# A change to a kernel

A Trainium2 kernel in raw Bass. Each change is traced through the code before it is run; then its result is given, and at the end why.

## The inputs

From the reference program:

~~~python
kernel_name = 'mk_flamingo_gated_d2_seqx_r4_555cb6'
~~~

The reference program's inputs, by name, type and shape:

~~~text
x: float32 [1, 2048, 256]
ctx_768: float32 [1, 1601, 192]
g_xattn: float32 [2]
g_ffn: float32 [2]
L0_xattn_Wq: float32 [256, 256]
L0_xattn_bq: float32 [256]
L0_xattn_Wkv: float32 [512, 192]
L0_xattn_bkv: float32 [512]
L0_xattn_Wo: float32 [256, 256]
L0_xattn_bo: float32 [256]
L0_ffn_gate_w: float32 [8, 256]
L0_ffn_shared_gate: float32 [512, 256]
L0_ffn_shared_up: float32 [512, 256]
L0_ffn_shared_down: float32 [256, 512]
L0_ffn_r_gate: float32 [8, 512, 256]
L0_ffn_r_up: float32 [8, 512, 256]
L0_ffn_r_down: float32 [8, 256, 512]
L1_xattn_Wq: float32 [256, 256]
L1_xattn_bq: float32 [256]
L1_xattn_Wk: float32 [192, 256]
L1_xattn_bk: float32 [256]
L1_xattn_Wv: float32 [192, 256]
L1_xattn_bv: float32 [256]
L1_xattn_W1: float32 [256, 512]
L1_xattn_b1: float32 [512]
L1_xattn_W2: float32 [512, 256]
L1_xattn_b2: float32 [256]
L1_ffn_Wg: float32 [256, 8]
L1_ffn_bg: float32 [8]
L1_ffn_W1: float32 [8, 256, 512]
L1_ffn_b1: float32 [8, 512]
L1_ffn_W2: float32 [8, 512, 256]
L1_ffn_b2: float32 [8, 256]
L1_ffn_gamma: float32 [256]
L1_ffn_beta: float32 [256]
~~~

## The kernel

This version passes the check below. Parts that the changes do not touch are left out, as marked.

~~~python
from contextlib import ExitStack
import concourse.bass as bass
from concourse import mybir
F32 = mybir.dt.float32
BF16 = mybir.dt.bfloat16
I32 = mybir.dt.int32
U32 = mybir.dt.uint32
ALU = mybir.AluOpType
ACT = mybir.ActivationFunctionType
AX = mybir.AxisListType
P = 128
S, D = 2048, 256
M, C = 1601, 192
# ... lines 14 to 19 stand in the diff
NC = -(-M // P)
MP = NC * P
CH = C // 2
QB = 512
NB = S // QB
TB = QB // P
HG = 4
NG = H // HG
# ... lines 28 to 31 left out
SHIFT = 3
# ... lines 33 to 43 left out
class Layer:
    def __init__(self, n):
        self.n = n
        self.mlp = n == 1
        self.top = n + 1
        self.slots = self.top * NT
        self.tiles = self.slots + E - 1
        self.tiles += 1 - self.tiles % 2
        self.experts = E + (n == 0)
def build(nc, a, out):
    ctx = ExitStack()
    with ctx:
        def sb(name, shape, dt=F32):
            return ctx.enter_context(nc.sbuf_tensor(name, shape, dt))
        layers = [Layer(0), Layer(1)]
# ... lines 59 to 69 stand in the diff
        ones = sb("ones", [P, P])
        head_sum = sb("head_sum", [P, H])
        head_rows = sb("head_rows", [P, H], BF16)
# ... lines 73 to 102 left out
        work = sb("work", [P, 5632])
        def view(region, at, shape, dt=F32):
            n = 1
            for s in shape:
                n *= s
            words = n if dt != BF16 else n // 2
            v = region[:, at:at + words]
            if dt != F32:
                v = v.bitcast(dt)
            if len(shape) == 2:
                v = v.rearrange("p (a b) -> p a b", b=shape[1])
            elif len(shape) == 3:
                v = v.rearrange("p (a b c) -> p a b c", b=shape[1], c=shape[2])
            return v, at + words
        q2, at = view(arena, 0, [H, QB], BF16)
        k2, at = view(arena, at, [H, MP], BF16)
        v_aug, at = view(arena, at, [NC, H, VW])
        PROBS = at
        probs, at = [None] * RING, PROBS
# ... lines 122 to 125 left out
        at = PROBS
# ... lines 127 to 132 left out
        at = 0
# ... lines 134 to 136 left out
        rest, at = view(work, at, [KD, QB])
        squares, at = view(work, at, [2, KD, QB], BF16)
        at = 0
# ... lines 140 to 143 left out
        pv_sb, at = view(work, at, [QB])
        sums, at = view(work, at, [QB])
        o_norm, at = view(work, at, [2, QB])
        oT, at = view(work, at, [KD, QB])
        hidT, at = view(work, at, [4, QB])
        y_tmp, at = view(work, at, [2 * D])
        G = KD * F
        g_shared, at = view(arena, 0, [KD, F])
        u_shared, at = view(arena, at, [KD, F])
        d_shared, at = view(arena, at, [4, D])
        w_gate, w_up, w_down, at = [None] * 2, None, None, 3 * G
        w_gate[0], at = view(arena, at, [E, KD, F])
        w_up, at = view(arena, at, [E, KD, F])
# ... lines 157 to 159 left out
        eb2, at = view(arena, at, [E, D])
        sh_hT, at = view(arena, PROBS, [4, QB])
        sh_act, at = view(arena, at, [2, QB])
        sh_y, at = view(arena, at, [2, D])
        squares1 = [view(arena, end_down, [KD, KB], BF16)[0],
                    view(w1[:, :, :].rearrange("p k n -> p (k n)"), 0, [KD, KB], BF16)[0]]
        got = [view(arena, i * PROBS, [NT, D])[0] for i in range(2)]
        flat = lambda t: t.rearrange("p a b -> p (a b)")
        halves = lambda t: [t[:, k, :] for k in range(KD)]
        rxT = [[halves(t) for t in (hidT[:, 0:KD, :], hidT[:, KD:2 * KD, :], w1[:, :, :],
                                    flat(w2[:, :, :]).rearrange("p (k q) -> p k q", q=QB))],
               [[view(arena, PROBS + 4 * 2 * QB, [QB])[0], y_tmp]] * NB]
        at = 0
        rows_in = [None] * 2
        rowsT = [None] * 2
        act_g = [None] * 2
        hT = [None] * 2
# ... lines 177 to 183 stand in the diff
            rows_out[i], at = view(work, at, [D])
        for i in range(2):
            w_now[i][0], _ = view(arena, i * G, [KD, F])
        w_now[0][1], _ = view(arena, 2 * G, [KD, F])
        w_now[1][1], at = view(work, at, [KD, F])
        at = 2 * KD * QB
        part1 = [[None] * 3, [None] * 3]
        for i in range(2):
            for j in range(3):
                part1[i][j], at = view(work, at, [KD, KB], BF16)
        full1, rest1 = [None] * 2, None
        full1[0], at = view(work, at, [KD, KB])
        full1[1], _ = view(work, 0, [KD, KB])
        rest1, _ = view(work, KD * QB, [KD, KB])
        TS = 2 * NT
        lg = sb("lg", [P, NT, E])
        mx = sb("mx", [P, NT, 8])
        ix = sb("ix", [P, NT, 8], U32)
        ixf = sb("ixf", [P, NT, 8])
# ... lines 203 to 209 stand in the diff
        slotf = sb("slotf", [P, TS])
        slot = sb("slot", [P, TS], U32)
        tilef = sb("tilef", [P, 48])
# ... lines 213 to 216 left out
        def sem(name):
            if name not in sems:
                sems[name] = nc.alloc_semaphore(name)
            return sems[name]
# ... lines 221 to 224 left out
        class Chain:
            def __init__(self, eng, name):
                self.eng, self.sem, self.n = eng, sem(name), 0
            def __call__(self, ins):
                self.n += 1
                ins.then_inc(self.sem, 1)
                self.eng.wait_ge(self.sem, self.n)
# ... lines 232 to 239 left out
        s_zero, s_set, s_pads = keep("zero_set"), keep("consts_set"), keep("context_padded")
        s_gate, s_sz, s_id, s_head = keep("gates_in"), keep("shift_zeroed"), keep("identity_set"), keep("head_rows_set")
        s_wk, s_wv, s_wq, s_kin = ([keep(f"{w}_in{l}") for l in range(2)] for w in ("wk", "wv", "wq", "k2"))
# ... lines 243 to 267 left out
        def load_k2(eng, l, g, done):
            rows = k_img[l].rearrange("j d h s -> (j d) h s")
            for i, kj, _, n in RUNS:
                eng.dma_start(k2[i * DH:(i + n) * DH, HG * g:HG * g + HG, :],
                              rows[kj * DH:(kj + n) * DH, HG * g:HG * g + HG, :]).then_inc(done, 16)
# ... lines 273 to 277 left out
        def project_v(c, bank):
            for ki in range(2):
                last = nc.tensor.matmul(ps[:, bank, 0:D], ctxT[0:CH + ki, ki, c * P:(c + 1) * P],
                                        wv[0:CH + ki, ki, :], start=(ki == 0), stop=(ki == 1))
            return last
        def copy_v(c, bank):
            return nc.scalar.activation(v_aug[:, c, :, 0:DH], ps[:, bank, 0:D].rearrange("p (h d) -> p h d", d=DH),
                                        ACT.Copy)
        def pad_v(chain):
            chain(nc.gpsimd.memset(v_aug[:, :, :, DH:VW], 0.0))
            chain(nc.gpsimd.memset(v_aug[:, 0:NC - 1, :, DH:DH + 1], 1.0))
            chain(nc.gpsimd.memset(v_aug[0:M - (NC - 1) * P, NC - 1, :, DH:DH + 1], 1.0))
        def ones_row(pool, n=1):
            nc.gpsimd.memset(k2[ROWS:ROWS + SHIFT, 0, :], 0.0).then_inc(s_kones, 1)
            pool.wait_ge(s_kones, 2 * n - 1)
            nc.gpsimd.memset(k2[ROWS:ROWS + SHIFT, 0, 0:M], 1.0).then_inc(s_kones, 1)
            pool.wait_ge(s_kones, 2 * n)
        def spread_ones(eng, done, n=1):
            eng.wait_ge(s_kones, 2 * n)
# ... lines 297 to 303 stand in the diff
            nc.vector.memset(ones[:, :], 1.0).then_inc(s_set, 1)
            for l in range(2):
                nc.vector.memset(norms[l][:, :], 0.0).then_inc(s_set, 1)
        def consts_pool(pool):
            chain = Chain(pool, "const_chain")
            chain(nc.gpsimd.memset(ident[:, :], 0.0))
            nc.gpsimd.affine_select(out=ident[:, :], in_=ident[:, :], compare_op=ALU.not_equal, fill=1.0,
                                    base=0, pattern=[[-1, P]], channel_multiplier=1).then_inc(s_id, 1)
            chain(nc.gpsimd.memset(below[:, :], 0.0))
            nc.gpsimd.affine_select(out=below[:, :], in_=below[:, :], compare_op=ALU.is_ge, fill=1.0,
# ... lines 314 to 319 stand in the diff
            for t in range(n):
                last = nc.vector.bn_stats(stats[:, t, :], src(t))
            step(last)
# ... lines 323 to 325 left out
            step(nc.vector.tensor_scalar(var_e[:, 0:n], mv[:, 0:n, 1], EPS, None, ALU.add))
            nc.vector.tensor_scalar(var_h[:, 0:n], var_e[:, 0:n], -0.5, None, ALU.mult)
            step(nc.vector.tensor_scalar(half_bits[:, 0:n], var_e[:, 0:n].bitcast(I32), 1, None,
# ... lines 329 to 335 stand in the diff
                                                    in1=rstd[:, 0:n], op0=ALU.add, op1=ALU.mult))
            for t in range(n):
                last = nc.vector.tensor_scalar(dst(t), src(t), mv[:, t, 0:1], rstd[:, t:t + 1], ALU.subtract,
                                               ALU.mult)
            return last
        def layer(L):
            l = L.n
            NTL, T = L.tiles, L.slots
            s_w, s_xn, s_rs, s_m1p = sem(f"attn_weights{l}"), sem(f"xn{l}"), sem(f"rest{l}"), sem(f"mid_parts{l}")
# ... lines 345 to 348 left out
            s_v, s_va, s_vz = sem(f"v_projected{l}"), sem(f"v_copied{l}"), sem(f"v_padded{l}")
# ... lines 350 to 358 left out
            def load_q2(eng, at, g, done=None):
                cols = bass.ds(at, QB)
                rows = q_img[l].rearrange("r d h s -> (r d) h s")
# ... lines 362 to 367 left out
            with nc.Block() as block:
                @block.sync
                def _(sp):
                    def store(n):
                        kind, b = items[n]
                        w = width(n)
                        sp.wait_ge(s_sp, n + 1)
                        store_parts(sp, (k_img if kind == "k" else q_img)[l], [part[n % 2][j][:, :, 0:w] for j in range(3)],
                                    slice(b * w, (b + 1) * w), kind == "q", s_po[n % 2])
                    if l == 0:
# ... lines 378 to 390 left out
                        load_wq(sp, 0)
                        for i, name in enumerate(["g_xattn", "g_ffn"]):
                            sp.dma_start(gates[:, 2 * i:2 * i + 2], spread(a[name], 2)).then_inc(s_gate, 16)
# ... lines 394 to 400 stand in the diff
                        sp.dma_start(w1[:, :, :], a["w1"].rearrange("(k p) n -> p k n", p=P)).then_inc(s_w, 16)
                        sp.dma_start(b1[:, :], a["b1"]).then_inc(s_w, 16)
                        sp.dma_start(w2[:, :, :], a["w2"].rearrange("(k p) n -> p k n", p=P)).then_inc(s_w, 16)
# ... lines 404 to 410 left out
                    for n in range(Q0):
                        store(n)
# ... lines 413 to 423 left out
                    sp.wait_ge(s_w, 16 * (5 if L.mlp else 3))
                @block.scalar
                def _(act):
# ... lines 427 to 447 left out
                    def values(cs):
                        for c in cs:
                            act.wait_ge(s_v, c + 1)
                            copy_v(c, vbank[c]).then_inc(s_va, 1)
# ... lines 452 to 481 left out
                def _(pe):
# ... lines 483 to 509 left out
                    def norm(n):
                        pe.wait_ge(s_sq, n + 1)
                        at = (4 - Q0 + n) * 4 * H
                        norm_sums(ps[:, 2, at:at + 4 * H], squares[:, n % 2, :, :], width(n) // 4).then_inc(s_nrm, 1)
                    def values(cs):
                        for c in cs:
                            if c >= 3:
                                pe.wait_ge(s_va, c - 2)
                            project_v(c, vbank[c]).then_inc(s_v, 1)
                    if l == 0:
# ... lines 520 to 530 left out
                        pe.wait_ge(s_va, 3)
# ... lines 532 to 540 left out
                        pe.wait_ge(s_va, 6)
# ... lines 542 to 554 left out
                    if l == 0:
                        pe.wait_ge(s_xtc, NB)
# ... lines 557 to 614 left out
                def _(pool):
                    if l == 0:
                        ones_row(pool)
                        consts_pool(pool)
                    for n in range(len(items)):
                        if n >= 2:
                            pool.wait_ge(s_nrm, n - 1)
                        pool.wait_ge(s_full, KD * (n + 1))
                        nc.gpsimd.tensor_tensor(squares[:, n % 2, :, 0:width(n)], full[n % 2][:, :, 0:width(n)],
                                                full[n % 2][:, :, 0:width(n)], ALU.mult).then_inc(s_sq, 1)
                        if l == 0 and n == 0:
                            pad_v(Chain(pool, "v_pad_chain"))
# ... lines 627 to 632 left out
            def keys_in(eng, groups):
                for g in groups:
                    if l == 1 and g == 0:
                        eng.wait_ge(s_kin[1], 64)
                    else:
                        eng.wait_ge(s_k2[g], 48 if g else 64)
            with nc.Block() as block:
# ... lines 640 to 642 left out
                def _(sp):
                    with asked(sp):
                        for i in range(2):
                            sp.wait_ge(s_po[i], 24 * Q0 + 96)
                        for g in range(1, NG):
                            load_k2(sp, l, g, s_ku)
                        sp.wait_ge(s_q2[0], 16 * 4)
                        def load_head(h):
                            for i, _, qj, n in RUNS:
                                sp.dma_start(q_head[i * DH:(i + n) * DH, :],
                                             q_img[l].rearrange("r d h s -> (r d) h s")
                                             [qj * DH:(qj + n) * DH, bass.ds(h, 1), :]
                                             .rearrange("p a s -> p (a s)")).then_inc(s_hq, 16)
                        def store_head(h):
                            sp.wait_ge(s_mo, h + 1)
                            for j in range(SHIFT):
                                sp.dma_start(shift_dram[l][j, bass.ds(h, 1), :]
                                             .rearrange("a (t q) -> (a t) q", q=P), max_parts[j]).then_inc(s_md, 16)
                        load_head(0)
                        store_head(0)
                        with sp.Fori(1, H) as h:
                            load_head(h)
                            store_head(h)
                        sp.wait_ge(s_md, 16 * SHIFT * H)
                        load_q2(sp, 0, 0, s_re)
                        sp.wait_ge(s_re, 16 * 4)
                @block.tensor
                def _(pe):
                    with asked(pe):
                        keys_in(pe, [0])
                        pe.wait_ge(s_ku, 48 * (NG - 1))
                        def head(h, first):
                            pe.wait_ge(s_hq, 48 if first else h * 48 + 48)
                            for t in range(NT):
                                bank = 4 * (t % 2)
                                if t >= 2:
                                    pe.wait_ge(s_mm, t - 1 if first else h * NT + t - 1)
                                for i in range(4):
                                    last = nc.tensor.matmul(
                                        ps[:, bank + i, 0:MW], q_head[0:ROWS, t * P:(t + 1) * P],
                                        k2[0:ROWS, bass.ds(h, 1), i * (MW - 1):i * (MW - 1) + MW]
                                        .rearrange("p a n -> p (a n)"), start=True, stop=True)
                                last.then_inc(s_ms, 1)
                            pe.wait_ge(s_mm, NT if first else h * NT + NT)
                            nc.tensor.transpose(ps[0:NT, 0, 0:P], top_neg, ident[:, :]).then_inc(s_mt, 1)
                            pe.wait_ge(s_mc, 1 if first else h + 1)
                        head(0, True)
                        with pe.Fori(1, H) as h:
                            head(h, False)
                @block.vector
                def _(dve):
                    with asked(dve):
                        def head(h, first):
                            for t in range(NT):
                                dve.wait_ge(s_ms, t + 1 if first else h * NT + t + 1)
                                nc.vector.tensor_reduce(top_neg[:, t:t + 1], ps[:, 4 * (t % 2):4 * (t % 2) + 4, 0:MW],
                                                        AX.XY, ALU.max, negate=True).then_inc(s_mm, 1)
                            dve.wait_ge(s_mt, 1 if first else h + 1)
                            nc.vector.tensor_copy(max_full, ps[0:NT, 0, 0:P]).then_inc(s_mc, 1)
                            dve.wait_ge(s_mc, 1 if first else h + 1)
                            if not first:
                                dve.wait_ge(s_md, h * 16 * SHIFT)
                            nc.vector.tensor_copy(max_parts[0], max_full).then_inc(s_m1, 1)
                            dve.wait_ge(s_m1, 1 if first else h + 1)
                            nc.vector.tensor_tensor(max_rest, max_full, max_parts[0], ALU.subtract).then_inc(s_m2, 1)
                            dve.wait_ge(s_m2, 1 if first else h + 1)
                            nc.vector.tensor_copy(max_parts[1], max_rest).then_inc(s_m3, 1)
                            dve.wait_ge(s_m3, 1 if first else h + 1)
                            nc.vector.tensor_tensor(max_parts[2], max_rest, max_parts[1], ALU.subtract
                                                    ).then_inc(s_mo, 1)
                        head(0, True)
                        with dve.Fori(1, H) as h:
                            head(h, False)
            s_qk, s_exp, s_pv, s_u = sem(f"scores{l}"), sem(f"exps{l}"), sem(f"pv{l}"), sem(f"pv_copied{l}")
            s_copy, s_inv = sem(f"pv_saved{l}"), sem(f"sums_inverted{l}")
            s_fill, s_ends = sem(f"list_filled{l}"), sem(f"x_normed{l}")
# ... lines 719 to 725 left out
            s_mx, s_ex, s_send, s_xs = (sem(f"tops{l}"), sem(f"top_exp{l}"), sem(f"rows_sent{l}"),
# ... lines 727 to 731 left out
            s_kr, s_km, s_kl, s_kd = (sem(f"k1_rest{l}"), sem(f"k1_mid{l}"), sem(f"k1_low{l}"),
# ... lines 733 to 748 left out
            with nc.Block() as block:
                @block.tensor
                def _(pe):
# ... lines 752 to 850 left out
                    def last_turn():
                        pe.wait_ge(s_ends, NB)
                        pe.wait_ge(s_u, NB * NG - 1)
# ... lines 854 to 856 left out
                    def last_logits():
                        pe.wait_ge(s_rc, KD)
                        logits(NB - 1, ps[:, 5, :]).then_inc(s_lg, 1)
                    def counts():
                        pe.wait_ge(s_oh, NB)
# ... lines 862 to 873 left out
                    def shared_down(b):
                        if b == 0:
                            pe.wait_ge(s_read7, use(NB, NO - 1))
# ... lines 877 to 891 left out
                    def k_norm(n):
                        pe.wait_ge(s_ks, KD * (n + 1))
                        norm_sums(ps[:, 3, n * 4 * H:(n + 1) * 4 * H], squares1[n % 2], KC).then_inc(s_kn, 1)
# ... lines 895 to 900 left out
                    else:
# ... lines 902 to 927 left out
                        pe.wait_ge(s_sy, NT)
# ... lines 929 to 935 left out
                def _(act):
                    for b in range(NB):
                        for u in range(STEPS):
# ... lines 939 to 941 left out
                            if half == 0 and b * NG * NC + w >= RING // 2:
                                act.wait_ge(s_pv, b * NG * NC + w - RING // 2 + 1)
                            nc.scalar.activation(probs[(b * STEPS + u) % RING], ps[:, buf:buf + 2, :],
                                                 ACT.Exp).then_inc(s_exp, 1)
                    def last_turn():
                        act.wait_ge(s_rt, 1)
                        for k in range(KD):
                            nc.scalar.activation(rxT[l][NB - 1][k], ps[:, 5 + k, :], ACT.Copy).then_inc(s_rc, 1)
# ... lines 950 to 969 left out
                    def k_item(n):
                        for ko in range(KD):
                            act.wait_ge(s_kp, n * KD + ko + 1)
                            if n >= 2 and ko == 0:
                                act.wait_ge(s_kl, n - 1)
                                act.wait_ge(s_kd[n % 2], 48)
# ... lines 976 to 981 left out
                    if l == 1:
                        last_turn()
                        act.wait_ge(s_mx, NB)
                        nc.scalar.activation(wts[:, 0, :], wts[:, 2, :], ACT.Exp).then_inc(s_ex, 1)
                    else:
# ... lines 987 to 996 left out
                        act.wait_ge(s_mx, NB)
# ... lines 998 to 1006 left out
                def _(dve):
# ... lines 1008 to 1011 left out
                    def group(b, g):
                        n = b * NG + g + 1
                        dve.wait_ge(s_pv, b * NG * NC + NC * (g + 1))
# ... lines 1015 to 1022 left out
                        nc.vector.tensor_tensor(o_norm[:, g % 2, :], pv_sb, sums, ALU.mult).then_inc(s_on, 1)
                        dve.drain()
                    def tail(b, now, first_group=None):
                        group(now, NG - 1)
                        k = 0
                        if L.mlp:
                            for f in range(4):
                                dve.wait_ge(s_full7, use(b, k))
                                nc.vector.tensor_scalar(hidT[:, f, :], ps[:, 7, :], b1[:, f:f + 1], 0.0,
                                                        ALU.add, ALU.max).then_inc(s_read7, 1)
                                k += 1
                        for pair in range(2):
                            dve.wait_ge(s_full7, use(b, k))
                            nc.vector.tensor_tensor(y_tmp.rearrange("p (t d) -> p t d", d=D),
                                                    ps[:, 7, :].rearrange("p (t d) -> p t d", d=D), b2[:, :, :],
                                                    ALU.add).then_inc(s_read7, 1)
                            dve.wait_ge(s_read7, use(b, k))
                            rows = x[:, now * TB + 2 * pair:now * TB + 2 * pair + 2, :]
                            nc.vector.scalar_tensor_tensor(out=rows, in0=y_tmp.rearrange("p (t d) -> p t d", d=D),
                                                           scalar=tg, in1=rows, op0=ALU.mult,
                                                           op1=ALU.add).then_inc(s_xup[pair], 1)
# ... lines 1044 to 1049 left out
                        norm_rows(step, tile(x), tile(xn)).then_inc(s_ends, 1)
# ... lines 1051 to 1054 left out
                    def route(b):
                        ts = range(b * TB, (b + 1) * TB)
                        rows = slice(b * TB, (b + 1) * TB)
# ... lines 1058 to 1062 left out
                        if l == 0:
                            last = nc.vector.tensor_copy(lg[:, rows, :], got_logits)
                        else:
                            last = nc.vector.tensor_tensor(lg[:, rows, :], got_logits,
                                                           rb[:, :].unsqueeze(1).broadcast_to([P, TB, E]), ALU.add)
                        if b < NB - 1:
                            last.then_inc(s_read7, 1)
                        step(last)
                        for t in ts:
                            last = nc.vector.max(mx[:, t, :], lg[:, t, :])
                        step(last)
                        for t in ts:
# ... lines 1075 to 1080 stand in the diff
                            for t in ts:
                                last = nc.vector.tensor_scalar(oh[:, k * NT + t, :], iota8[:, :], ixf[:, t, k:k + 1],
                                                               None, ALU.is_equal)
# ... lines 1084 to 1087 left out
                    for b in range(NB):
# ... lines 1089 to 1139 left out
                    nc.vector.tensor_copy(slot[:, 0:T], slotf[:, 0:T]).then_inc(s_slot, 1)
# ... lines 1141 to 1153 left out
                    if l == 0:
                        for b in range(GP, NB):
                            for f in range(4):
                                shared_hidden(b, f)
                            for t in range(TB):
                                n = TB * b + t
                                dve.wait_ge(s_sd, n + 1)
                                nc.vector.scalar_tensor_tensor(out=x[:, n, :], in0=ps[:, (7, 4)[n % 2], 0:D],
                                                               scalar=tgate[:, 2:3], in1=x[:, n, :], op0=ALU.mult,
                                                               op1=ALU.add).then_inc(s_sy, 1)
# ... lines 1164 to 1178 left out
                def _(sp):
# ... lines 1180 to 1188 left out
                    def over_group(g):
                        if l == 0 and g < 3:
                            src, dst = a[("sg", "su", "sd")[g]], (g_shared, u_shared, d_shared)[g]
                            sp.dma_start(dst, src.rearrange("(k p) n -> p k n", p=P)).then_inc(s_se, 16)
# ... lines 1193 to 1196 left out
                        sp.wait_ge(s_po[i], 24 * Q0 + 96)
                    for g in range(1, NG):
                        load_q2(sp, 0, g)
# ... lines 1200 to 1206 stand in the diff
                        for g in range(NG):
                            sp.wait_ge(s_qk, b * STEPS + 2 * NC * (g + 1))
                            if b < NB - 1:
                                load_q2(sp, (b + 1) * QB, g)
# ... lines 1211 to 1214 left out
                    gather_heads(NB - 1, NG - 1)
                    sp.wait_ge(s_pv, NB * NG * NC)
                    if l == 0:
# ... lines 1218 to 1226 left out
                        sp.wait_ge(s_sd, NT)
# ... lines 1228 to 1246 left out
                    sp.wait_ge(s_fill, 16)
                @block.gpsimd
                def _(pool):
                    if l == 0:
                        for b in range(GP):
                            for f in range(4):
                                n = 4 * b + f
                                pool.wait_ge(s_sa, n + 1)
                                nc.gpsimd.tensor_tensor(sh_hT[:, f, :], sh_hT[:, f, :], sh_act[:, n % 2, :], ALU.mult
                                                        ).then_inc(s_hm, 1)
                            for t in range(TB):
                                n = TB * b + t
                                pool.wait_ge(s_sy, n + 1)
                                nc.gpsimd.tensor_tensor(x[:, n, :], x[:, n, :], sh_y[:, n % 2, :], ALU.add
                                                        ).then_inc(s_sx, 1)
                    pool.wait_ge(s_slot, 1)
                    pool.wait_ge(s_fill, 16)
                    if l == 0:
                        pool.wait_ge(s_xs, 1)
# ... lines 1266 to 1272 stand in the diff
            s_t, s_tc, s_gu, s_ga, s_h = (sem(f"tile_T{l}"), sem(f"tile_Tc{l}"), sem(f"tile_gu{l}"),
# ... lines 1274 to 1299 stand in the diff
                    def expert(i):
                        if i not in number:
                            number[i] = pe.value_load(tile_e[0:1, i:i + 1], min_val=0, max_val=E - 1)
                        return number[i]
                    def turn_rows(i):
                        pe.wait_ge(s_ld[i % 2], 16 * (i // 2 + 1))
                        for k in range(KD):
                            last = nc.tensor.transpose(ps[:, i % 2, k * P:(k + 1) * P],
                                                       rows_in[i % 2][:, k * P:(k + 1) * P], ident[:, :])
# ... lines 1309 to 1322 left out
                    def down(i):
                        e = expert(i)
                        pe.wait_ge(s_h, i + 1)
                        if i >= 2:
                            pe.wait_ge(s_y, i - 1)
                        for k in range(4):
                            last = nc.tensor.matmul(ps[:, 6 + i % 2, 0:D], hT[i % 2][:, k, :],
                                                    w_down[:, bass.ds(e, 1), k, :].rearrange("p a n -> p (a n)"),
                                                    start=(k == 0), stop=(k == 3))
                        last.then_inc(s_dn, 1)
# ... lines 1333 to 1335 left out
                    for i in range(1, NTL):
                        up(i)
                        if i + 1 < NTL:
# ... lines 1339 to 1344 stand in the diff
                        e = act.value_load(tile_e[0:1, i:i + 1], min_val=0, max_val=E - 1)
                        if i >= 2:
                            act.wait_ge(s_gu, i - 1)
                        nc.scalar.activation(w_now[i % 2][0].rearrange("p k n -> p (k n)"),
                                             w_gate[l][:, bass.ds(e, 1), :, :].rearrange("p a k n -> p (a k n)"),
                                             ACT.Copy).then_inc(s_wg, 1)
                    copy_gate(0)
                    copy_gate(1)
                    for i in range(NTL):
                        if l == 0:
                            act.wait_ge(s_gu, i + 1)
                            if i >= 2:
                                act.wait_ge(s_h, i - 1)
                            nc.scalar.activation(act_g[i % 2], ps[:, 2 + 2 * (i % 2), :]
                                                 .rearrange("p (f n) -> p f n", n=P), ACT.Silu).then_inc(s_ga, 1)
                        else:
                            act.wait_ge(s_ga, i + 1)
                            if i >= 2:
                                act.wait_ge(s_dn, i - 1)
# ... lines 1364 to 1375 stand in the diff
                            if i >= 2:
                                dve.wait_ge(s_dn, i - 1)
                            nc.vector.tensor_tensor(hT[i % 2], act_g[i % 2], ps[:, 3 + 2 * (i % 2), :]
                                                    .rearrange("p (f n) -> p f n", n=P), ALU.mult).then_inc(s_h, 1)
                        else:
# ... lines 1381 to 1384 left out
                            nc.vector.tensor_tensor(act_g[i % 2], ps[:, 2 + 2 * (i % 2), :]
                                                    .rearrange("p (f n) -> p f n", n=P),
                                                    eb1[:, bass.ds(e, 1), :].rearrange("p a f -> p (a f)").unsqueeze(2)
                                                    .broadcast_to([P, 4, P]), ALU.add).then_inc(s_ga, 1)
# ... lines 1389 to 1395 left out
                    def finish(i):
                        if l == 1:
                            e = dve.value_load(tile_e[0:1, i:i + 1], min_val=0, max_val=E - 1)
                        dve.wait_ge(s_dn, i + 1)
                        if i >= 2:
                            dve.wait_ge(s_st[i % 2], 16 * (i // 2))
                        if l == 0:
                            nc.vector.tensor_copy(rows_out[i % 2], ps[:, 6 + i % 2, 0:D]).then_inc(s_y, 1)
                        else:
                            nc.vector.tensor_tensor(rows_out[i % 2], ps[:, 6 + i % 2, 0:D],
                                                    eb2[:, bass.ds(e, 1), :].rearrange("p a n -> p (a n)"), ALU.add
                                                    ).then_inc(s_y, 1)
                    copy_rows(0)
# ... lines 1409 to 1471 stand in the diff
                        nc.vector.tensor_scalar(gamma, gamma, tg, None, ALU.mult)
# ... lines 1473 to 1479 stand in the diff
                                in0=got[0][:, ts, :].rearrange("p t d -> p (t d)"), scalar=tg,
                                in1=x[:, ts, :].rearrange("p t d -> p (t d)"), op0=ALU.mult, op1=ALU.add))
                            chain(norm_rows(chain, lambda t: x[:, b * TB + t, :], lambda t: xn[:, b * TB + t, :]))
                            continue
                        for t in range(b * TB, (b + 1) * TB):
                            last = nc.vector.scalar_tensor_tensor(out=xn[:, t, :], in0=got[0][:, t, :],
                                                                  scalar=wts[:, 2, t:t + 1], in1=xn[:, t, :],
                                                                  op0=ALU.mult, op1=ALU.add)
                        chain(last)
                        for t in range(b * TB, (b + 1) * TB):
                            last = nc.vector.scalar_tensor_tensor(out=got[0][:, t, :], in0=got[1][:, t, :],
                                                                  scalar=wts[:, 1, t:t + 1], in1=xn[:, t, :],
                                                                  op0=ALU.mult, op1=ALU.add)
                        chain(last)
                        chain(norm_rows(chain, lambda t: got[0][:, b * TB + t, :], lambda t: got[0][:, b * TB + t, :]))
                        gb = gamma.unsqueeze(1).broadcast_to([P, TB, D])
                        bb = beta.unsqueeze(1).broadcast_to([P, TB, D])
# ... lines 1497 to 1502 stand in the diff
def layout(inputs, np):
    t = {k: np.asarray(v) for k, v in inputs.items()}
    kv = t["L0_xattn_Wkv"].reshape(H, 2, DH, C)
    bkv = t["L0_xattn_bkv"].reshape(H, 2, DH)
# ... lines 1507 to 1509 left out
    turn = lambda w: flat(np.swapaxes(w.reshape(w.shape[:-1] + (H, DH)), -1, -2)).reshape(w.shape)
# ... lines 1511 to 1538 left out
~~~

## The check

Each version is built for the chip and then run in the instruction-level simulator with its race detector on. The run must end, and the outputs must be finite and agree with the reference within bounds. A version can fail by a data race, a semaphore race, a deadlock, NaN or inf, wrong values, a read of memory that it has not written, or a refusal by the build. The simulator fills memory that was never written with NaN and refuses most reads of bytes that still belong to an earlier tile. The race detector takes semaphore waits and drains, with what follows from them, as order. Queue order serves between TensorE's matmuls and transposes, except in the row-tile case below; on another engine it does not order a compute instruction's write after an earlier compute instruction's read, whatever the distance. It also counts as data races, when nothing orders them, two engines on one PSUM bank and 32-partition quadrant, reads included; two matmuls from different row tiles of one tiling mode into one bank and quadrant; and two Pool instructions in which different Q7 cores both read or both write the same 16 partitions, the cores being counted from each operand's start partition. A wait on an engine's compute instruction covers its earlier compute instructions. Most reads of SBUF or PSUM bytes last written under another tensor's name are refused, padding included.

## Change 1, to the kernel above

~~~diff
--- before.py
+++ after.py
@@ -14,6 +14,7 @@
 H, DH = 16, 16
 F, E = 512, 8
 EPS = 1e-5
+DX = D + 2
 SCALE = 1.0 / DH ** 0.5
 NT = S // P
 KD = D // P
@@ -59,11 +60,14 @@
         k_img = [nc.dram_tensor(f"k_img{l}", [3, DH, H, MP], BF16).ap() for l in range(2)]
         q_img = [nc.dram_tensor(f"q_img{l}", [3, DH, H, S], BF16).ap() for l in range(2)]
         shift_dram = [nc.dram_tensor(f"shift{l}", [SHIFT, H, S], BF16).ap() for l in range(2)]
-        list_x = [nc.dram_tensor(f"list_x{l.n}", [(l.tiles + 1) * P, D], F32).ap() for l in layers]
-        list_y = [nc.dram_tensor(f"list_y{l.n}", [l.tiles * P, D], F32).ap() for l in layers]
+        list_x = [nc.dram_tensor(f"list_x{l.n}", [(l.tiles + 1) * P, DX], F32).ap() for l in layers]
+        y_tok = [nc.dram_tensor(f"y_tok{l.n}", [l.top * S, D], F32).ap() for l in layers]
         x = sb("x", [P, NT, D])
-        xn = sb("xn", [P, NT, D])
-        zero = sb("zero", [P, D])
+        xt = sb("xt", [P, NT, DX])
+        xn = xt[:, :, 0:D]
+        zero = sb("zero", [P, DX])
+        dest_f = sb("dest_f", [P, 4])
+        dest = sb("dest", [P, 4], U32)
         ctxT = sb("ctxT", [CH + 1, 2, MP])
         ident = sb("ident", [P, P])
         below = sb("below", [P, P])
@@ -177,7 +181,7 @@
         rows_out = [None] * 2
         w_now = [[None] * 2, [None] * 2]
         for i in range(2):
-            rows_in[i], at = view(work, at, [D])
+            rows_in[i], at = view(work, at, [DX])
             rowsT[i], at = view(work, at, [KD, P])
             act_g[i], at = view(work, at, [4, P])
             hT[i], at = view(work, at, [4, P])
@@ -203,7 +207,7 @@
         wts = sb("wts", [P, 3, NT])
         oh = sb("oh", [P, TS, E])
         tot = sb("tot", [P, TS, E])
-        scan = [sb(f"scan{i}", [P, TS, E]) for i in range(2)]
+        scan = [view(work, i * TS * E, [TS, E])[0] for i in range(2)]
         ends = [sb(f"ends{i}", [P, E]) for i in range(2)]
         padc = sb("padc", [P, 2, E])
         padi = sb("padi", [P, 2, E], I32)
@@ -297,7 +301,8 @@
             eng.dma_start(k2[ROWS:ROWS + SHIFT, 1:H, :],
                           k2[ROWS:ROWS + SHIFT, 0:1, :].broadcast_to([SHIFT, H - 1, MP])).then_inc(done, 16)
         def consts_dve():
-            nc.vector.memset(zero[:, :], 0.0).then_inc(s_zero, 1)
+            nc.vector.memset(zero[:, D:DX], float(2 * S))
+            nc.vector.memset(zero[:, 0:D], 0.0).then_inc(s_zero, 1)
             nc.vector.memset(ctxT[0:CH, :, M:MP], 0.0)
             nc.vector.memset(ctxT[CH:CH + 1, 1, 0:M], 1.0)
             nc.vector.memset(ctxT[CH:CH + 1, 1, M:MP], 0.0).then_inc(s_pads, 1)
@@ -314,6 +319,9 @@
                                     base=0, pattern=[[-1, P]], channel_multiplier=1)
             nc.gpsimd.iota(iota8[:, :], pattern=[[1, E]], base=0, channel_multiplier=0,
                            allow_small_or_imprecise_dtypes=True)
+            nc.gpsimd.memset(xt[:, :, D + 1:DX], 0.0)
+            nc.gpsimd.iota(xt[:, :, D:D + 1].rearrange("p t a -> p (t a)"), pattern=[[P, NT]], base=0,
+                           channel_multiplier=1, allow_small_or_imprecise_dtypes=True)
             nc.gpsimd.iota(iota_tile[:, :], pattern=[[P, 48]], base=0, channel_multiplier=0,
                            allow_small_or_imprecise_dtypes=True)
         def norm_rows(step, src, dst, n=TB):
@@ -329,7 +337,7 @@
                                          ALU.logical_shift_right))
             step(nc.vector.tensor_scalar(root_bits[:, 0:n], half_bits[:, 0:n], -1.0, float(0x5F3759DF), ALU.mult,
                                          ALU.add))
-            for _ in range(4):
+            for _ in range(3):
                 step(nc.vector.tensor_tensor(newton[:, 0:n], rstd[:, 0:n], rstd[:, 0:n], ALU.mult))
                 step(nc.vector.tensor_tensor(newton[:, 0:n], newton[:, 0:n], var_h[:, 0:n], ALU.mult))
                 step(nc.vector.scalar_tensor_tensor(out=rstd[:, 0:n], in0=newton[:, 0:n], scalar=1.5,
@@ -394,7 +402,7 @@
                         sp.wait_ge(s_zero, 1)
                         for i in range(2):
                             sp.dma_start(shift_dram[i].rearrange("r h s -> (r h) s").rearrange("a (n s) -> a n s", n=4),
-                                         zero[0:SHIFT * H, :].bitcast(BF16).unsqueeze(1)
+                                         zero[0:SHIFT * H, 0:D].bitcast(BF16).unsqueeze(1)
                                          .broadcast_to([SHIFT * H, 4, 2 * D])).then_inc(s_sz, 16)
                         spread_ones(sp, s_k2[0])
                     if L.mlp:
@@ -1075,6 +1083,7 @@
                             last = nc.vector.max_index(ix[:, t, :], mx[:, t, :], lg[:, t, :])
                         step(last)
                         if l == 1:
+                            nc.vector.tensor_copy(xt[:, rows, D + 1], ix[:, rows, 0])
                             nc.vector.tensor_tensor(wts[:, 2, rows], mx[:, rows, 1], mx[:, rows, 0], ALU.subtract)
                         step(nc.vector.tensor_copy(ixf[:, rows, :], ix[:, rows, :]))
                         for k in range(L.top):
@@ -1200,7 +1209,7 @@
                         load_k2(sp, l, g, s_k2[g])
                     n = L.tiles + 1
                     sp.dma_start(list_x[l].rearrange("(t p) d -> p t d", p=P),
-                                 zero[:, :].unsqueeze(1).broadcast_to([P, n, D])).then_inc(s_fill, 16)
+                                 zero[:, :].unsqueeze(1).broadcast_to([P, n, DX])).then_inc(s_fill, 16)
                     for b in range(NB):
                         if b:
                             gather_heads(b - 1, NG - 1)
@@ -1266,7 +1275,7 @@
                     for i in range(T):
                         nc.gpsimd.indirect_dma_start(
                             out=list_x[l], out_offset=bass.IndirectOffsetOnAxis(ap=slot[:, i:i + 1], axis=0),
-                            in_=xn[:, i % NT, :], in_offset=None).then_inc(s_send, 16)
+                            in_=xt[:, i % NT, :], in_offset=None).then_inc(s_send, 16)
                     pool.wait_ge(s_send, 16 * T)
             s_ld = [sem(f"rows_in{l}_{i}") for i in range(2)]
             s_st = [sem(f"rows_out{l}_{i}") for i in range(2)]
@@ -1274,26 +1283,41 @@
                                           sem(f"tile_act{l}"), sem(f"tile_h{l}"))
             s_dn, s_y = sem(f"tile_down{l}"), sem(f"tile_y{l}")
             s_wg, s_wu = sem(f"tile_gate_in{l}"), sem(f"tile_up_in{l}")
+            s_df, s_de = sem(f"tile_choice{l}"), sem(f"tile_dest{l}")
+            s_back = [sem(f"rows_back{l}_{b}") for b in range(NB)]
+            s_o, s_xf = sem(f"out{l}"), sem(f"x_final{l}")
+            s_v, s_va = sem(f"next_v_projected{l}"), sem(f"next_v_copied{l}")
             with nc.Block() as block:
                 @block.sync
                 def _(sp):
                     def load(i):
                         if i >= 2:
                             sp.wait_ge(s_t, i - 1)
+                            sp.wait_ge(s_de, i - 1)
                         sp.dma_start(rows_in[i % 2], list_x[l][i * P:(i + 1) * P, :]).then_inc(s_ld[i % 2], 16)
-                    def store(i):
-                        sp.wait_ge(s_y, i + 1)
-                        sp.dma_start(list_y[l][i * P:(i + 1) * P, :], rows_out[i % 2]).then_inc(s_st[i % 2], 16)
-                    for i in range(3):
+                    for i in range(NTL):
                         load(i)
-                    for i in range(NTL):
-                        if i + 3 < NTL:
-                            load(i + 3)
-                        store(i)
-                    sp.wait_ge(s_st[0], 16 * (NTL // 2 + 1))
-                    sp.wait_ge(s_st[1], 16 * (NTL // 2))
+                    if l == 0:
+                        sp.wait_ge(s_dn, NTL)
                     for i in range(2):
                         sp.wait_ge(s_ld[i], 16 * (NTL // 2 + 1 - i))
+                        sp.wait_ge(s_st[i], 16 * (NTL // 2 + 1 - i))
+                    for b in range(NB):
+                        for k in range(L.top):
+                            sp.dma_start(got[k][:, b * TB:(b + 1) * TB, :],
+                                         y_tok[l][k * S + b * QB:k * S + (b + 1) * QB, :]
+                                         .rearrange("(t p) d -> p t d", p=P)).then_inc(s_back[b], 16)
+                    if l == 0:
+                        spread_ones(sp, s_kin[1], 2)
+                        for i in range(2):
+                            sp.wait_ge(s_kd[i], 96)
+                        load_k2(sp, 1, 0, s_kin[1])
+                    else:
+                        to = out.rearrange("o (t p) d -> p (o t) d", p=P)
+                        for b in range(NB):
+                            sp.wait_ge(s_xf, b + 1)
+                            sp.dma_start(to[:, b * TB:(b + 1) * TB, :], x[:, b * TB:(b + 1) * TB, :]).then_inc(s_o, 16)
+                        sp.wait_ge(s_o, 16 * NB)
                 @block.tensor
                 def _(pe):
                     number = {}
@@ -1339,6 +1363,11 @@
                             turn_rows(i + 1)
                         down(i - 1)
                     down(NTL - 1)
+                    if l == 0:
+                        for c in range(NC):
+                            if c >= 4:
+                                pe.wait_ge(s_va, c - 3)
+                            project_v(c, c % 4).then_inc(s_v, 1)
                 @block.scalar
                 def _(act):
                     def copy_gate(i):
@@ -1364,12 +1393,29 @@
                             nc.scalar.activation(hT[i % 2], act_g[i % 2], ACT.Relu).then_inc(s_h, 1)
                         if i + 2 < NTL:
                             copy_gate(i + 2)
+                    if l == 0:
+                        for c in range(NC):
+                            act.wait_ge(s_v, c + 1)
+                            copy_v(c, c % 4).then_inc(s_va, 1)
                 @block.vector
                 def _(dve):
                     def copy_rows(i):
                         dve.wait_ge(s_t, i + 1)
                         nc.vector.tensor_copy(rowsT[i % 2], ps[:, i % 2, 0:D].rearrange("p (k n) -> p k n", n=P)
                                               ).then_inc(s_tc, 1)
+                    def place(i):
+                        j = i % 4
+                        if i >= 4:
+                            dve.wait_ge(s_st[i % 2], 16 * (i // 2 - 1))
+                        token, first = rows_in[i % 2][:, D:D + 1], rows_in[i % 2][:, D + 1:DX]
+                        if l == 0:
+                            nc.vector.tensor_copy(dest[:, j:j + 1], token).then_inc(s_de, 1)
+                        else:
+                            nc.vector.tensor_scalar(dest_f[:, j:j + 1], first, tilef[:, i:i + 1], float(S),
+                                                    ALU.not_equal, ALU.mult).then_inc(s_df, 1)
+                            dve.wait_ge(s_df, i + 1)
+                            nc.vector.tensor_tensor(dest[:, j:j + 1], dest_f[:, j:j + 1], token, ALU.add
+                                                    ).then_inc(s_de, 1)
                     def hidden(i):
                         if l == 0:
                             dve.wait_ge(s_ga, i + 1)
@@ -1409,63 +1455,22 @@
                     if l == 0:
                         copy_up(0)
                         copy_up(1)
+                    place(0)
                     copy_rows(1)
                     hidden(0)
+                    place(1)
                     if l == 0:
                         copy_up(2)
                     for i in range(1, NTL):
                         if i + 1 < NTL:
                             copy_rows(i + 1)
                         hidden(i)
+                        if i + 1 < NTL:
+                            place(i + 1)
                         finish(i - 1)
                         if l == 0 and i + 2 < NTL:
                             copy_up(i + 2)
                     finish(NTL - 1)
-            s_back = [sem(f"rows_back{l}_{t}") for t in range(4)]
-            s_o, s_xf = sem(f"out{l}"), sem(f"x_final{l}")
-            s_v, s_va = sem(f"next_v_projected{l}"), sem(f"next_v_copied{l}")
-            with nc.Block() as block:
-                @block.gpsimd
-                def _(pool):
-                    for t in range(NT):
-                        for k in range(L.top):
-                            i = k * NT + t
-                            nc.gpsimd.indirect_dma_start(
-                                out=got[k][:, t, :], out_offset=None, in_=list_y[l],
-                                in_offset=bass.IndirectOffsetOnAxis(ap=slot[:, i:i + 1], axis=0)
-                            ).then_inc(s_back[t // TB], 16)
-                        if l == 0 and t == 0:
-                            ones_row(pool, 2)
-                    if l == 0:
-                        pad_v(Chain(pool, "v_pad_chain1"))
-                @block.tensor
-                def _(pe):
-                    if l == 0:
-                        for c in range(NC):
-                            if c >= 4:
-                                pe.wait_ge(s_va, c - 3)
-                            project_v(c, c % 4).then_inc(s_v, 1)
-                @block.scalar
-                def _(act):
-                    if l == 0:
-                        for c in range(NC):
-                            act.wait_ge(s_v, c + 1)
-                            copy_v(c, c % 4).then_inc(s_va, 1)
-                @block.sync
-                def _(sp):
-                    if l == 0:
-                        spread_ones(sp, s_kin[1], 2)
-                        for i in range(2):
-                            sp.wait_ge(s_kd[i], 96)
-                        load_k2(sp, 1, 0, s_kin[1])
-                    else:
-                        dst = out.rearrange("o (t p) d -> p (o t) d", p=P)
-                        for b in range(NB):
-                            sp.wait_ge(s_xf, b + 1)
-                            sp.dma_start(dst[:, b * TB:(b + 1) * TB, :], x[:, b * TB:(b + 1) * TB, :]).then_inc(s_o, 16)
-                        sp.wait_ge(s_o, 16 * NB)
-                @block.vector
-                def _(dve):
                     tg = tgate[:, 2 + l:3 + l]
                     chain = Chain(dve, f"back_chain{l}")
                     if l == 1:
@@ -1473,7 +1478,7 @@
                         chain(nc.vector.tensor_scalar(beta, beta, tg, None, ALU.mult))
                     for b in range(NB):
                         ts = slice(b * TB, (b + 1) * TB)
-                        dve.wait_ge(s_back[b], 16 * TB * L.top)
+                        dve.wait_ge(s_back[b], 16 * L.top)
                         if l == 0:
                             chain(nc.vector.scalar_tensor_tensor(
                                 out=x[:, ts, :].rearrange("p t d -> p (t d)"),
@@ -1497,6 +1502,18 @@
                         chain(nc.vector.tensor_tensor(got[0][:, ts, :], got[0][:, ts, :], gb, ALU.mult))
                         chain(nc.vector.tensor_tensor(x[:, ts, :], x[:, ts, :], bb, ALU.add))
                         nc.vector.tensor_tensor(x[:, ts, :], x[:, ts, :], got[0][:, ts, :], ALU.add).then_inc(s_xf, 1)
+                @block.gpsimd
+                def _(pool):
+                    for i in range(NTL):
+                        pool.wait_ge(s_de, i + 1)
+                        pool.wait_ge(s_y, i + 1)
+                        nc.gpsimd.indirect_dma_start(
+                            out=y_tok[l], out_offset=bass.IndirectOffsetOnAxis(ap=dest[:, i % 4:i % 4 + 1], axis=0),
+                            in_=rows_out[i % 2], in_offset=None, bounds_check=L.top * S - 1, oob_is_err=False
+                        ).then_inc(s_st[i % 2], 16)
+                    if l == 0:
+                        ones_row(pool, 2)
+                        pad_v(Chain(pool, "v_pad_chain1"))
         for L in layers:
             layer(L)
             free_semaphores()
~~~

### Trace

1. Hunks in order.
 - `DX = D + 2` = 258.
 - DRAM: `list_x` rows widen to 258 words, `list_y` goes, `y_tok` [top*S, D] comes.
 - SBUF: `xt` [P,16,258] with `xn` as its first 256 columns, `zero` 258 wide, new `dest_f`, `dest`.
 - `rows_in` becomes [DX] in `work`; `scan` moves from its own tensors to `work` words 0..511.
 - `zero[:, D:DX]` = 4096.0; Pool fills `xt` columns D (token number) and D+1 (0).
 - Newton steps 4 to 3; the shift zeroing reads `zero[.., 0:D]`.
 - Layer 1 route copies `ix[..,0]` to `xt` column D+1.
 - The fill and the send use DX.
 - Tile block: `place`, `s_df`, `s_de`; Pool scatters rows to `y_tok`; SP reads them back into `got`; the last block is merged in, so the barrier goes.

2. Space. Added bytes per partition: `xt` 128, `zero` 8, `dest_f` and `dest` 32. Removed: two scans of 32*8*4 = 1024. Net shrinkage. In `work`, per i: 258+256+512+512+256 = 1794; two make 3588, and `w_now[1][1]` adds 1024, giving 4612 of 5632. It fits.

3. Sentinels. A padded list row has token = first = 4096. Layer 0: dest 4096 > 2047, skipped. Layer 1: `first != tilef` gives 2048, plus 4096 = 6144 > 4095, skipped. Real rows: the iota with pattern [[128,16]] and channel step 1 gives t*128+p, the order that `(t p) d -> p t d` reads. Layer 1 writes row token for its first choice and 2048+token for its second, so every `y_tok` row is written once. Two fp32 integers whose sum stays below 2^24 add exactly. `tilef` must hold the tile's expert on all partitions; its lines are left out.

4. `zero` has two memsets and only the second increments `s_zero`; a wait on it covers the first. `xt` columns D and D+1 come from Pool in an earlier block than the send. The column-D+1 copy in route follows `step(last)` over `max_index`, and the later `s_slot` increment covers it. Its previous DMA readers ended at `s_send` 16*T in layer 0.

5. Newton. A 3.4% first guess gives about 1.7e-3, 4.7e-6, then below fp32 rounding. Three are enough.

6. Tile counts: layer 0, 16+7 = 23, odd; layer 1, 32+7 = 39. The final SP waits on `s_st` in layer 0 are 16*12 and 16*11; even scatters are 12 and odd ones 11. Exact.

7. Is `place(i)` after its load? `copy_rows(i)` waits `s_t` i+1, whose transpose followed `s_ld`; `place(0)`, `place(1)` and `place(i+1)` each come after their `copy_rows`. Reuse of `rows_in`: `load(i)` waits `s_t` i-1 and `s_de` i-1, so both readers of tile i-2 are finished.

8. Can the loads deadlock? load(2) needs `place(0)`, which is before hidden(0). load(4) needs `place(2)`, DVE's trip 1 after hidden(1), which needs up(1); PE reaches turn_rows(4) only in trip 3. `place(4)` in DVE's trip 3 waits `s_st[0]` 16, scatter 0, which needs finish(0) of trip 1. Progress holds to trip 22.

9. `dest` slot reuse: i=4 waits 16 (scatter 0), i=6 waits 32 (scatter 2). Could scatter 2's partial counts satisfy i=4's wait? Scatter 2 needs `s_y` 3, and finish(2) itself waits `s_st[0]` >= 16 after `place(4)`. No mixing. `dest_f` is a write after a read on one engine; scatter i-4 waited `s_de` i-3, and DVE waits for that scatter, which orders it.

10. Merged block, PSUM. `project_v(0..3)` writes banks 0-3. Banks 0 and 1 were last read by copy_rows(22) and (21), needed by up(22). Banks 2 and 3 were read by Silu and by the `hT` multiply, covered by `s_h` 23 in `down(22)`. From c=4, `s_va` c-3 protects the bank.

11. Merged block, arena. `got[0]` is words 0..4095, over `w_now` and `w_gate`; `k2` starts at 4096 and runs to 17408, `v_aug` follows over `w_up` and `w_down`. SP waits `s_dn` 23 or all scatters; Pool's `ones_row` follows `s_y` 23; ACT's `copy_v` follows a PE matmul after `down(22)`. Copies out of `w_gate` and `w_up` were needed by the last up. All readers are finished.

12. Read-back. `y_tok` is read after both full `s_st` counts. `s_back[b]` receives top DMAs and DVE waits 16*top, the full total. The scatters name disjoint rows, as the sends into `list_x` do.

13. `scan` in `work` 0..511. Are those words idle while DVE scans? `pv_sb` is DVE's own and finished by the last tail. But `full1[1]` is also `view(work, 0, [KD, KB])`, and in layer 0 ACT's `k_item` works on the next keys in this same block. `s_kd` reaching 96 with 48 per item means two items per parity, so `full1[1]` is used. The printed gates of item 1 are only `s_kp`; the `s_kl` wait starts at n=2. Where PE projects item 1, and what ACT awaits before it, stands in left-out lines (929-935, 987-1006), as do the scans' lines. Such an overlap would be a race, but the printed lines do not fix it either way.

14. Remaining operands. `not_equal` with a [P,1] scalar and an immediate is an ordinary two-op tensor_scalar. Writes to U32 `dest` are in SBUF. `xn` slices keep a unit inner step; a flattening of `xn` in an unseen line would be a trouble, and none is printed.

15. Weighing. The new index path, slot reuse, sentinels and barrier removal all close. The riskiest new access is `scan` against `full1[1]`, only partly visible; if it fails, it fails as a data race. For the merged block the closing line is `pe.wait_ge(s_h, i + 1)` in `down`, with SP's full `s_st` waits. The forecast is a pass with a real reservation on `scan`.

Verdict before the run: it passes the check (chance of passing: 62 in 100).

### Result

The version passed the check.

## Why change 1 passed

A near version deadlocked:

~~~text
DeadlockException: Deadlock detected!
simulate(): machine quiescent with 17 timeline(s) still parked — deadlock:
  core 0 I-11262: parked on SemWait { wait: SyncWait { sync_type: semaphore, id: 226, ant_name: Some("rows_back0_0"), wait_mode: sem_ge_imm, wait_value: Some(64), wait_reg: None }, receive_overhead_ns: 7 }
  core 0 I-11566: parked on SemWait { wait: SyncWait { sync_type: semaphore, id: 97, ant_name: Some("barrier_Pool_Activation_PE_DVE_SP_release"), wait_mode: sem_ge_imm, wait_value: Some(1), wait_reg: None }, receive_overhead_ns: 4 }
[cut]
~~~

From that version to this one:

~~~diff
--- before.py
+++ after.py
@@ -1479,5 +1479,5 @@
                     for b in range(NB):
                         ts = slice(b * TB, (b + 1) * TB)
-                        dve.wait_ge(s_back[b], 16 * TB * L.top)
+                        dve.wait_ge(s_back[b], 16 * L.top)
                         if l == 0:
                             chain(nc.vector.scalar_tensor_tensor(
~~~

The easiest break was the count on `s_back[b]`. The old Pool gathers raised it once per token tile and choice, so `16 * TB * L.top` was the full total. SP now reads back one `QB`-row piece per choice: `sp.dma_start(got[k][:, b * TB:(b + 1) * TB, :], ...).then_inc(s_back[b], 16)` inside `for k in range(L.top)`. The full count is therefore 16 in layer 0 and 32 in layer 1, which `dve.wait_ge(s_back[b], 16 * L.top)` asks for.

The near version kept the old factor. With `TB` = 4 and `L.top` = 1 it waits for 64, and the message shows I-11262 parked on `rows_back0_0` with `wait_value: Some(64)`. Only 16 can arrive. I-11566, parked on the barrier release, is likely an engine held up by DVE never arriving. Layer 1 would ask for 128 against 32 (not run).

The rule comes from the code: a wait may not exceed the sum of increments that can reach it. The DMA page adds that only the full 16 of a DMA means its data has landed. So 16 and 32 are the right values, neither too high nor too low. SP issues these reads only after both full `s_st` counts, so `y_tok` is complete by then.

On a chip. No chip run of this version is shown, and a pass in the simulator leaves that open.

The trace in hindsight. The forecast was right. Step 12 decided it: one DMA per choice raises `s_back[b]`, and DVE waits for "16*top, the full total", 16 and 32. Steps 6 to 9 close the new scatter ring: 12 and 11 scatters in layer 0, and a slot reused only after its scatter has landed.



Step 13 rested on left-out lines, for the scans, for `k_item` and for where `pv_sb` starts in `work`; the pass settles for the simulator that `scan` in `work` meets no reported race. Step 3 left `tilef` open, and the correct values settle that it holds each tile's expert on the partitions used. Step 14's doubt about an unseen flattening of `xn` is settled too, since the build accepted the kernel.

To carry over. When per-tile DMAs are replaced by fewer, larger ones on the same semaphore, recount the increments per wait and compare them with every wait value, for each layer's trip count.
